# A change to a kernel

A Trainium2 kernel in Tile for eight cores. Each change is traced through the code before it is run; then its result is given, and at the end why.

## The inputs

From the reference program:

~~~python
kernel_name = 'mk_sandwich_d1_jaxref_r4_9d0476'
~~~

The reference program's inputs, by name, type and shape, before any split over the cores:

~~~text
L0_attn_x: bfloat16 [4, 1024, 256]
L0_attn_W_dq: bfloat16 [64, 256]
L0_attn_W_uq: bfloat16 [256, 64]
L0_attn_W_dkv: bfloat16 [64, 256]
L0_attn_W_uk: bfloat16 [256, 64]
L0_attn_W_uv: bfloat16 [256, 64]
L0_attn_W_o: bfloat16 [256, 256]
L0_ffn_Wg: bfloat16 [256, 8]
L0_ffn_gamma: bfloat16 [8, 256]
L0_ffn_beta: bfloat16 [8, 256]
L0_ffn_W1: bfloat16 [8, 256, 1024]
L0_ffn_b1: bfloat16 [8, 1024]
L0_ffn_W2: bfloat16 [8, 1024, 256]
L0_ffn_b2: bfloat16 [8, 256]
~~~

## The kernel

This version passes the check below.

~~~python
import numpy as np
import ml_dtypes
import concourse.bass as bass
from concourse import mybir
F32 = mybir.dt.float32
BF16 = mybir.dt.bfloat16
F16 = mybir.dt.float16
ALU = mybir.AluOpType
ACTF = mybir.ActivationFunctionType
AX = mybir.AxisListType
def input_shard_spec():
    return {"L0_attn_x": (("core_a", "core_b"), None, None)}
def kernel(tc, ins, outs):
    nc = tc.nc
    out = outs[0]
    x = ins["L0_attn_x"]
    NE, D, FF = 8, 256, 1024
    C = 112
    p_idx = np.arange(128)
    ident_np = np.eye(128, dtype=np.float32).astype(ml_dtypes.bfloat16)
    blk_np = np.repeat((p_idx[:, None] // 16 == np.arange(8)[None, :])[:, :, None], 128, axis=2)
    blk_np = blk_np.reshape(128, 1024).astype(np.float16)
    dm = np.zeros((2, 128, 64), np.float32)
    for hh in range(2):
        dm[hh] = np.where(p_idx[:, None] <= 2 * np.arange(64)[None, :] + hh, 0.0, -60000.0)
    dm_np = dm.astype(np.float16)
    tri_np = (p_idx[:, None] < p_idx[None, :]).astype(np.float32)
    pack_np = np.concatenate(
        [tri_np, np.ones((128, 128)), np.tile(np.arange(1, C + 1)[None, :], (128, 1))],
        axis=1,
    ).astype(ml_dtypes.bfloat16)
    dmq_np = np.zeros((2, 128, 1792), np.float32)
    for hh in range(2):
        dmq_np[hh] = np.where(np.arange(1792)[None, :] - 768 <= 2 * p_idx[:, None] + hh, 0.0, -1e30)
    dmq_d = nc.inline_tensor(dmq_np.astype(ml_dtypes.bfloat16), name="c_dmq")
    id_d = nc.inline_tensor(ident_np, name="c_id")
    pack_d = nc.inline_tensor(pack_np, name="c_pack")
    blk_d = nc.inline_tensor(blk_np, name="c_blk")
    dm_d = nc.inline_tensor(dm_np, name="c_dm")
    half = nc.sync.partition_id() % 2
    half_pe = nc.tensor.partition_id() % 2
    with tc.block(schedule_with_timeline_sim=True):
        with (
            tc.sbuf_pool(name="const", bufs=1) as cp,
            tc.sbuf_pool(name="work", bufs=2) as wp,
            tc.sbuf_pool(name="prob", bufs=4) as pp,
            tc.psum_pool(name="ps_s", bufs=2) as ps_s,
            tc.psum_pool(name="ps_o", bufs=1) as ps_o,
            tc.psum_pool(name="ps_m", bufs=3) as ps_m,
        ):
            x_sb = cp.tile([128, 8, 256], BF16, name="x_sb")
            x_own = cp.tile([128, 4, 256], BF16, name="x_own")
            xv = x[0].rearrange("(t p) c -> p t c", p=128)
            nc.sync.dma_start(out=x_sb[:, 0:2, :], in_=xv[:, 0:2, :])
            wdq = cp.tile([64, 256], BF16, name="wdq")
            wdkv = cp.tile([64, 256], BF16, name="wdkv")
            wuq = cp.tile([128, 2, 64], BF16, name="wuq")
            wuk = cp.tile([128, 2, 64], BF16, name="wuk")
            wuv = cp.tile([128, 2, 64], BF16, name="wuv")
            wo = cp.tile([128, 2, 256], BF16, name="wo")
            ident_t = cp.tile([128, 128], BF16, name="ident")
            ident = ident_t[:]
            pack = cp.tile([128, 256 + C], BF16, name="pack")
            tri = pack[:, 0:128]
            ones = pack[:, 128:256]
            iota1 = pack[:, 256 : 256 + C]
            nc.scalar.dma_start(out=ident, in_=id_d[:])
            nc.scalar.dma_start(out=wdkv[:], in_=ins["L0_attn_W_dkv"][:])
            nc.sync.dma_start(out=wdq[:], in_=ins["L0_attn_W_dq"][:])
            nc.scalar.dma_start(out=wuq[:], in_=ins["L0_attn_W_uq"][:].rearrange("(a p) l -> p a l", p=128))
            nc.sync.dma_start(out=wuk[:], in_=ins["L0_attn_W_uk"][:].rearrange("(a p) l -> p a l", p=128))
            blk = cp.tile([128, 8, 128], F16, name="blk")
            nc.scalar.dma_start(out=blk[:], in_=blk_d[:].rearrange("p (i q) -> p i q", i=8))
            nc.sync.dma_start(out=x_sb[:, 2:4, :], in_=xv[:, 2:4, :])
            dmask = cp.tile([128, 64], F16, name="dmask")
            nc.sync.dma_start(out=dmask[:], in_=dm_d[bass.ds(half, 1), :, :].squeeze(0))
            nc.scalar.dma_start(out=wuv[:], in_=ins["L0_attn_W_uv"][:].rearrange("(a p) l -> p a l", p=128))
            nc.scalar.dma_start(out=wo[:], in_=ins["L0_attn_W_o"][:].rearrange("(a p) l -> p a l", p=128))
            nc.sync.dma_start(out=x_sb[:, 4:8, :], in_=xv[:, 4:8, :])
            xo = x[0].rearrange("(j p h) c -> h p j c", p=128, h=2)
            nc.sync.dma_start(out=x_own[:], in_=xo[bass.ds(half, 1), :, :, :].squeeze(0))
            nc.sync.dma_start(out=pack[:], in_=pack_d[:])
            nhalf = cp.tile([128, 8], F32, name="nhalf")
            nc.gpsimd.memset(nhalf[:], -0.5)
            warm = cp.tile([128, 1], F32, name="warm")
            nc.scalar.activation(warm[:], nhalf[:, 0:1], ACTF.Exp)
            wg = cp.tile([128, 2, 8], BF16, name="wg")
            nc.sync.dma_start(out=wg[:], in_=ins["L0_ffn_Wg"][:].rearrange("(a p) e -> p a e", p=128))
            vecs = cp.tile([128, 128], BF16, name="vecs")
            nc.gpsimd.memset(vecs[:], 0.0)
            nc.sync.dma_start(out=vecs[0:16, :], in_=ins["L0_ffn_gamma"][:].rearrange("e (a p) -> (e a) p", p=128))
            nc.sync.dma_start(out=vecs[16:32, :], in_=ins["L0_ffn_beta"][:].rearrange("e (a p) -> (e a) p", p=128))
            nc.sync.dma_start(out=vecs[32:96, :], in_=ins["L0_ffn_b1"][:].rearrange("e (a p) -> (e a) p", p=128))
            nc.sync.dma_start(out=vecs[96:112, :], in_=ins["L0_ffn_b2"][:].rearrange("e (a p) -> (e a) p", p=128))
            w1 = cp.tile([128, NE, 2, FF], BF16, name="w1")
            w2 = cp.tile([128, NE, 8, D], BF16, name="w2")
            for e in range(NE):
                nc.sync.dma_start(out=w1[:, e], in_=ins["L0_ffn_W1"][e].rearrange("(a p) f -> p a f", p=128))
                nc.sync.dma_start(out=w2[:, e], in_=ins["L0_ffn_W2"][e].rearrange("(a p) d -> p a d", p=128))
            ident16 = cp.tile([128, 128], F16, name="ident16")
            nc.scalar.copy(ident16[:], ident)
            v_aug = cp.tile([128, 8, 16, 17], BF16, name="v_aug")
            nc.gpsimd.memset(v_aug[:, :, :, 16:17], 1.0)
            def rpow(dst, src, eps):
                n = src.shape[-1]
                t = wp.tile([128, 8], F32, name="rp_t")
                nc.vector.tensor_scalar(t[:, 0:n], src, eps, None, ALU.add)
                nc.gpsimd.tensor_tensor(dst, t[:, 0:n], nhalf[:, 0:n], ALU.pow)
            wT = cp.tile([128, 2, 128], BF16, name="wT")
            pw = ps_m.tile([128, 2, 128], BF16, tag="m")
            for a in range(2):
                nc.tensor.transpose(pw[:, a, 0:64], wdq[:, a * 128 : (a + 1) * 128], ident[0:64, 0:64])
                nc.tensor.transpose(pw[:, a, 64:128], wdkv[:, a * 128 : (a + 1) * 128], ident[0:64, 0:64])
            nc.scalar.copy(wT[:], pw[:])
            wuqT = cp.tile([64, 2, 128], BF16, name="wuqT")
            pu = ps_m.tile([64, 2, 128], BF16, tag="m")
            for a in range(2):
                nc.tensor.transpose(pu[:, a, :], wuq[:, a, :], ident)
            nc.scalar.copy(wuqT[:], pu[:])
            z16 = cp.tile([64, 64], F16, name="z16")
            pz = ps_m.tile([64, 64], F32, tag="m")
            for a in range(2):
                nc.tensor.matmul(pz[:], lhsT=wuq[:, a, :], rhs=wuk[:, a, :], start=(a == 0), stop=(a == 1))
            nc.scalar.copy(z16[:], pz[:])
            mk = cp.tile([64, 256], F16, name="mk")
            pm = ps_m.tile([64, 256], F32, tag="m")
            nc.tensor.matmul(pm[:], lhsT=z16[:], rhs=wdq[:], start=True, stop=True)
            nc.scalar.copy(mk[:], pm[:])
            woT = cp.tile([128, 2, 256], BF16, name="woT")
            veff = cp.tile([64, 256], F16, name="veff")
            def prep_veff():
                pwo = ps_m.tile([128, 2, 256], BF16, tag="m")
                for a in range(2):
                    for b in range(2):
                        nc.tensor.transpose(pwo[:, a, b * 128 : (b + 1) * 128], wo[:, b, a * 128 : (a + 1) * 128], ident)
                nc.scalar.copy(woT[:], pwo[:])
                pv = ps_m.tile([64, 256], F32, tag="m")
                for a in range(2):
                    nc.tensor.matmul(pv[:], lhsT=wuv[:, a, :], rhs=woT[:, a, :], start=(a == 0), stop=(a == 1))
                nc.scalar.copy(veff[:], pv[:])
            vecT = cp.tile([128, 112], F32, name="vecT")
            b1T = cp.tile([128, 64], BF16, name="b1T")
            nb1 = cp.tile([128, 64], F32, name="nb1")
            def prep_vecs():
                pvt = ps_m.tile([128, 128], BF16, tag="m")
                nc.tensor.transpose(pvt[:], vecs[:], ident)
                nc.vector.tensor_copy(vecT[:], pvt[:, 0:112])
                nc.vector.tensor_copy(b1T[:], pvt[:, 32:96])
                nc.gpsimd.tensor_scalar(nb1[:], vecT[:, 32:96], -1.0, 0.0, ALU.mult, ALU.add)
            kT = cp.tile([128, 2, 1024], F16, name="kT")
            qm_all = cp.tile([128, 4, 2, 8, 128], F16, name="qm_all")
            def prep(j):
                on_act = nc.scalar.copy
                on_dve = nc.vector.tensor_copy
                early = on_act if j < 2 else on_dve
                h = wp.tile([128, 2, 256], F16, name="h")
                mv = wp.tile([128, 2, 2], F32, name="mv")
                rs = wp.tile([128, 2], F32, name="rs")
                for u in range(2):
                    st = wp.tile([128, 6], F32, name="st")
                    nc.vector.bn_stats(out=st[:], in_=x_sb[:, 2 * j + u, :])
                    nc.vector.bn_aggr(out=mv[:, u, :], in_=st[:])
                rpow(rs[:], mv[:, :, 1], 1e-5)
                if j == 0:
                    for u in range(2):
                        nc.vector.tensor_scalar(
                            h[:, u, :], x_sb[:, 2 * j + u, :], mv[:, u, 0:1], rs[:, u : u + 1], ALU.subtract, ALU.mult
                        )
                else:
                    nmr = wp.tile([128, 2], F32, name="nmr")
                    nc.vector.scalar_tensor_tensor(nmr[:], mv[:, :, 0], -1.0, rs[:], ALU.mult, ALU.mult)
                    for u in range(2):
                        nc.gpsimd.tensor_scalar(
                            h[:, u, :], x_sb[:, 2 * j + u, :], rs[:, u : u + 1], nmr[:, u : u + 1], ALU.mult, ALU.add
                        )
                ph = ps_m.tile([128, 2, 256], F16, tag="m")
                for u in range(2):
                    for a in range(2):
                        nc.tensor.transpose(
                            ph[:, a, u * 128 : (u + 1) * 128], h[:, u, a * 128 : (a + 1) * 128], ident16[:]
                        )
                hT = wp.tile([128, 2, 256], F16, name="hT")
                on_dve(hT[:], ph[:])
                pc = ps_m.tile([64, 256], F32, tag="m")
                for a in range(2):
                    nc.tensor.matmul(pc[:], lhsT=wT[:, a, 64:128], rhs=hT[:, a, :], start=(a == 0), stop=(a == 1))
                pa = ps_m.tile([64, 128], F32, tag="m")
                for a in range(2):
                    own = hT[:, a, :].rearrange("p (q h) -> p q h", h=2)[:, :, bass.ds(half_pe, 1)]
                    nc.tensor.matmul(
                        pa[:], lhsT=wT[:, a, 0:64], rhs=own.rearrange("p q h -> p (q h)"), start=(a == 0), stop=(a == 1)
                    )
                ca = wp.tile([64, 256], F16, name="ca")
                on_dve(ca[:], pc[:])
                aq = wp.tile([64, 128], F16, name="aq")
                early(aq[:], pa[:])
                pq = ps_m.tile([128, 2, 128], F32, tag="m")
                for g in range(2):
                    nc.tensor.matmul(pq[:, g, :], lhsT=wuqT[:, g, :], rhs=aq[:], start=True, stop=True)
                pk = ps_m.tile([128, 2, 256], F32, tag="m")
                for g in range(2):
                    nc.tensor.matmul(pk[:, g, :], lhsT=mk[:, g * 128 : (g + 1) * 128], rhs=ca[:], start=True, stop=True)
                qT = wp.tile([128, 2, 128], F16, name="qT")
                on_dve(qT[:], pq[:])
                early(kT[:, 0, j * 256 : (j + 1) * 256], pk[:, 0, :])
                qm = qm_all[:, j]
                for g in range(2):
                    eng = nc.gpsimd if (j > 1 or (j == 1 and g == 1)) else nc.vector
                    eng.tensor_tensor(
                        qm[:, g], qT[:, g, :].unsqueeze(1).to_broadcast([128, 8, 128]), blk[:], ALU.mult
                    )
                    if g == 0:
                        early(kT[:, 1, j * 256 : (j + 1) * 256], pk[:, 1, :])
                if j == 0:
                    prep_veff()
                pvv = ps_m.tile([128, 2, 256], F32, tag="m")
                for u in range(2):
                    nc.tensor.matmul(pvv[:, u, :], lhsT=ca[:, u * 128 : (u + 1) * 128], rhs=veff[:], start=True, stop=True)
                on_act(v_aug[:, 2 * j : 2 * j + 2, :, 0:16], pvv[:].rearrange("p u (h d) -> p u h d", d=16))
            pend = [cp.tile([128, 16, 128], BF16, name=f"pend{i}") for i in range(2)]
            def attention(j, hook=None):
                qm = qm_all[:, j]
                o = ps_o.tile([128, 16, 17], F32, name="o")
                first = [True]
                chunks = [(kb, g) for kb in range(2 * j + 1) for g in range(2)] + [(2 * j + 1, None)]
                def scores(kb, g):
                    s = ps_s.tile([128, 2, 512], F32, name="s")
                    end = g is None
                    masked = kb >= 2 * j
                    for n in range(2):
                        gg = n if end else g
                        rhs = qm[:, gg, :, 64:128] if end else qm[:, gg, 4 * n : 4 * n + 4, :]
                        nc.tensor.matmul(
                            s[:, n, :],
                            lhsT=kT[:, gg, kb * 128 : (kb + 1) * 128],
                            rhs=rhs,
                            start=True,
                            stop=not masked,
                        )
                        if masked:
                            nh = 8 if end else 4
                            dst = s[:, n, :].rearrange("p (i q) -> p i q", i=nh)[:, :, 0:64]
                            nc.tensor.matmul(
                                dst,
                                lhsT=ident16[:],
                                rhs=dmask[:].unsqueeze(1).to_broadcast([128, nh, 64]),
                                start=False,
                                stop=True,
                            )
                    if not end:
                        p = pp.tile([128, 8, 128], BF16, name="p")
                        nc.scalar.activation(
                            p[:], s[:].rearrange("p a (i q) -> p (a i) q", q=128), ACTF.Exp, scale=0.25
                        )
                    else:
                        p = pend[j % 2]
                        nc.scalar.activation(
                            p[:, :, 64:128], s[:].rearrange("p a (i q) -> p (a i) q", q=64), ACTF.Exp, scale=0.25
                        )
                    return p
                def pvmm(kb, g, p, last):
                    heads = range(16) if g is None else range(8 * g, 8 * g + 8)
                    for n, hd in enumerate(heads):
                        nc.tensor.matmul(
                            o[:, hd, :],
                            lhsT=p[:, n, :],
                            rhs=v_aug[:, kb, hd, :],
                            start=first[0],
                            stop=last,
                            skip_group_check=True,
                        )
                        first[0] = False
                prev = None
                for c in chunks:
                    p = scores(*c)
                    if prev is not None:
                        pvmm(*prev, False)
                    if hook is not None:
                        hook()
                    prev = (*c, p)
                pvmm(*prev, True)
                return o
            x1 = cp.tile([128, 4, 256], F32, name="x1")
            sh = cp.tile([128, 4], F32, name="sh")
            xf = cp.tile([128, 4, 256], F32, name="xf")
            xh = cp.tile([128, 4, 256], F16, name="xh")
            cw16 = cp.tile([128, 4, 8], F16, name="cw16")
            mask = cp.tile([128, 4, 8], BF16, name="mask")
            oh = cp.tile([128, 4, NE, C], BF16, name="oh")
            iota8 = cp.tile([128, 8], F32, name="iota8")
            nc.gpsimd.iota(iota8[:], pattern=[[1, 8]], base=0, channel_multiplier=0, allow_small_or_imprecise_dtypes=True)
            rl_all = cp.tile([128, 4, 16], F32, name="rl_all")
            pos_all = cp.tile([128, 4, 8], BF16, name="pos_all")
            etile = cp.tile([128, 1], F32, name="etile")
            nc.gpsimd.memset(etile[:], float(np.e))
            def at(t, j):
                return t[:, j] if isinstance(j, int) else t[:, bass.ds(j, 1)].squeeze(1)
            def post(j, o, fb=None):
                x1j, shj, xoj = at(x1, j), at(sh, j).unsqueeze(1), at(x_own, j)
                if fb is None:
                    rl, xfj, xhj, cwj = rl_all[:, j, :], xf[:, j, :], xh[:, j, :], cw16[:, j, :]
                else:
                    rl, xfj, xhj, cwj = fb
                nc.vector.reciprocal(rl, o[:, :, 16])
                y = wp.tile([128, 16, 16], F32, name="y")
                nc.vector.tensor_tensor(y[:], o[:, :, 0:16], rl.unsqueeze(2).to_broadcast([128, 16, 16]), ALU.mult)
                yf = y[:].rearrange("p h d -> p (h d)")
                st = wp.tile([128, 6], F32, name="st2")
                mv = wp.tile([128, 2], F32, name="mv2")
                rs = wp.tile([128, 1], F32, name="rs2")
                nc.vector.bn_stats(out=st[:], in_=yf)
                nc.vector.bn_aggr(out=mv[:], in_=st[:])
                rpow(rs[:], mv[:, 1:2], 1e-5)
                nc.vector.scalar_tensor_tensor(x1j, yf, rs[:, 0:1], xoj, ALU.mult, ALU.add)
                nc.gpsimd.tensor_tensor(shj, mv[:, 0:1], rs[:], ALU.mult)
                st1 = wp.tile([128, 6], F32, name="st3")
                mv1 = wp.tile([128, 2], F32, name="mv3")
                r1 = wp.tile([128, 1], F32, name="r1")
                nc.vector.bn_stats(out=st1[:], in_=x1j)
                nc.vector.bn_aggr(out=mv1[:], in_=st1[:])
                rpow(r1[:], mv1[:, 1:2], 1e-5)
                nc.vector.tensor_scalar(xfj, x1j, mv1[:, 0:1], r1[:, 0:1], ALU.subtract, ALU.mult)
                vx = wp.tile([128, 1], F32, name="vx")
                nc.vector.tensor_scalar(vx[:], r1[:], r1[:, 0:1], mv1[:, 1:2], ALU.mult, ALU.mult)
                rh = wp.tile([128, 1], F32, name="rh")
                rpow(rh[:], vx[:], 1e-6)
                rinv = wp.tile([128, 1], F32, name="rinv")
                nc.vector.reciprocal(rinv[:], rh[:])
                nc.vector.tensor_scalar(xhj, xfj, rh[:, 0:1], None, ALU.mult)
                px = ps_m.tile([128, 2, 128], F16, tag="m")
                for a in range(2):
                    nc.tensor.transpose(px[:, a, :], xhj[:, a * 128 : (a + 1) * 128], ident16[:])
                xhT = wp.tile([128, 2, 128], F16, name="xhT")
                nc.vector.tensor_copy(xhT[:], px[:])
                pg = ps_m.tile([128, 8], F32, tag="m")
                for a in range(2):
                    nc.tensor.matmul(pg[:], lhsT=xhT[:, a, :], rhs=wg[:, a, :], start=(a == 0), stop=(a == 1))
                top = wp.tile([128, 8], F32, name="top")
                nc.vector.max(out=top[:], in_=pg[:])
                ix = wp.tile([128, 8], mybir.dt.uint32, name="ix")
                nc.vector.max_index(out=ix[:], in_max=top[:], in_values=pg[:])
                ixf = wp.tile([128, 2], F32, name="ixf")
                nc.vector.tensor_copy(ixf[:], ix[:, 0:2])
                dlt = wp.tile([128, 1], F32, name="dlt")
                nc.vector.tensor_scalar(dlt[:], top[:, 1:2], top[:, 0:1], rinv[:, 0:1], ALU.subtract, ALU.mult)
                ex = wp.tile([128, 1], F32, name="ex")
                nc.gpsimd.tensor_tensor(ex[:], etile[:], dlt[:], ALU.pow)
                wts = wp.tile([128, 2], F32, name="wts")
                nc.vector.tensor_scalar(wts[:, 1:2], ex[:], 1.0, None, ALU.add)
                nc.vector.reciprocal(wts[:, 0:1], wts[:, 1:2])
                nc.vector.tensor_tensor(wts[:, 1:2], ex[:], wts[:, 0:1], ALU.mult)
                c1 = wp.tile([128, 8], F32, name="c1")
                nc.vector.tensor_scalar(c1[:], iota8[:], ixf[:, 0:1], wts[:, 0:1], ALU.is_equal, ALU.mult)
                c2 = wp.tile([128, 8], F32, name="c2")
                nc.vector.tensor_scalar(c2[:], iota8[:], ixf[:, 1:2], wts[:, 1:2], ALU.is_equal, ALU.mult)
                nc.vector.tensor_tensor(cwj, c1[:], c2[:], ALU.add)
                if fb is not None:
                    return
                nc.vector.tensor_scalar(mask[:, j, :], cw16[:, j, :], 0.0, None, ALU.is_gt)
                pr = ps_m.tile([128, 8], F32, tag="m")
                nc.tensor.matmul(pr[:], lhsT=tri, rhs=mask[:, j, :], start=True, stop=(j % 2 == 0))
                if j % 2 == 1:
                    nc.tensor.matmul(pr[:], lhsT=ones, rhs=mask[:, j - 1, :], start=False, stop=True)
                pos = pos_all[:, j, :]
                nc.vector.scalar_tensor_tensor(pos, pr[:], 1.0, mask[:, j, :], ALU.add, ALU.mult)
                nc.vector.tensor_tensor(
                    oh[:, j],
                    iota1.unsqueeze(1).to_broadcast([128, NE, C]),
                    pos.unsqueeze(2).to_broadcast([128, NE, C]),
                    ALU.is_equal,
                )
            b2p = cp.tile([8, 256], F16, name="b2p")
            def prep_b2():
                pb = ps_m.tile([128, 2, 8], F32, tag="m")
                for e in range(NE):
                    for a in range(2):
                        for f in range(8):
                            nc.tensor.matmul(
                                pb[:, a, e : e + 1],
                                lhsT=w2[:, e, f, a * 128 : (a + 1) * 128],
                                rhs=b1T[:, 8 * e + f : 8 * e + f + 1],
                                start=(f == 0),
                                stop=(f == 7),
                            )
                bt = wp.tile([128, 2, 8], F16, name="bt")
                nc.vector.tensor_tensor(bt[:], pb[:], vecT[:, 96:112].rearrange("p (e a) -> p a e", a=2), ALU.add)
                pbt = ps_m.tile([8, 256], F16, tag="m")
                for a in range(2):
                    nc.tensor.transpose(pbt[:, a * 128 : (a + 1) * 128], bt[:, a, :], ident16[:])
                nc.vector.tensor_copy(b2p[:], pbt[:])
            acc = cp.tile([128, 4, 256], F32, name="acc")
            outb = cp.tile([128, 4, 256], BF16, name="outb")
            def ffn(j0, late):
                tiles = (j0, j0 + 1)
                def evac_copy(dst, src):
                    if late:
                        nc.scalar.copy(dst, src)
                    else:
                        nc.vector.tensor_copy(dst, src)
                xn = wp.tile([128, 2, NE, C], BF16, name="xn", bufs=1)
                for a in range(2):
                    for hf in range(2):
                        px = ps_m.tile([128, 4, C], F32, tag="m")
                        for n, j in enumerate(tiles):
                            nc.tensor.matmul(
                                px[:],
                                lhsT=xh[:, j, a * 128 : (a + 1) * 128],
                                rhs=oh[:, j, 4 * hf : 4 * hf + 4, :],
                                start=(n == 0),
                                stop=(n == 1),
                            )
                        for i in range(4):
                            e = 4 * hf + i
                            ga = vecT[:, 2 * e + a : 2 * e + a + 1]
                            be = vecT[:, 16 + 2 * e + a : 17 + 2 * e + a]
                            if late and i % 2:
                                nc.scalar.activation(xn[:, a, e, :], px[:, i, :], ACTF.Identity, bias=be, scale=ga)
                            else:
                                nc.vector.tensor_scalar(xn[:, a, e, :], px[:, i, :], ga, be, ALU.mult, ALU.add)
                        yield
                oht = wp.tile([128, 2, NE, 128], BF16, name="oht", bufs=1)
                cwT = wp.tile([8, 2, 128], F16, name="cwT")
                pws = ps_m.tile([128, 8], F32, tag="m")
                for e in range(NE):
                    for n, j in enumerate(tiles):
                        nc.tensor.matmul(
                            pws[0:C, e : e + 1], lhsT=oh[:, j, e, :], rhs=cw16[:, j, e : e + 1], start=(n == 0), stop=(n == 1)
                        )
                wsl = wp.tile([128, 8], F32, name="wsl")
                nc.vector.tensor_copy(wsl[0:C, :], pws[0:C, :])
                for n, j in enumerate(tiles):
                    pt = ps_m.tile([128, NE, 128], BF16, tag="m")
                    for e in range(NE):
                        nc.tensor.transpose(pt[0:C, e, :], oh[:, j, e, :], ident)
                    evac_copy(oht[0:C, n], pt[0:C])
                    pct = ps_m.tile([8, 128], F16, tag="m")
                    nc.tensor.transpose(pct[:], cw16[:, j, :], ident16[:])
                    evac_copy(cwT[:, n, :], pct[:])
                    yield
                eo = wp.tile([128, NE, 256], BF16, name="eo", bufs=1)
                for e in range(NE):
                    hT = wp.tile([128, 8, C], BF16, name="hT_ffn")
                    for hf in range(2):
                        if late:
                            pht = ps_s.tile([128, 2, 512], F32, name="s")
                            ph = pht[:, 0, 0 : 4 * C].rearrange("p (f c) -> p f c", c=C)
                        else:
                            pht = ps_m.tile([128, 4, C], F32, tag="m")
                            ph = pht[:]
                        for i in range(4):
                            f = 4 * hf + i
                            for a in range(2):
                                nc.tensor.matmul(
                                    ph[:, i, :],
                                    lhsT=w1[:, e, a, f * 128 : (f + 1) * 128],
                                    rhs=xn[:, a, e, :],
                                    start=(a == 0),
                                    stop=(a == 1),
                                )
                        nc.vector.tensor_tensor(
                            hT[:, 4 * hf : 4 * hf + 4, :],
                            ph,
                            nb1[:, 8 * e + 4 * hf : 8 * e + 4 * hf + 4].unsqueeze(2).to_broadcast([128, 4, C]),
                            ALU.max,
                        )
                        yield
                    po = ps_m.tile([128, 256], F32, tag="m")
                    for f in range(8):
                        nc.tensor.matmul(
                            po[0:C, :], lhsT=hT[:, f, :], rhs=w2[:, e, f, :], start=(f == 0), stop=(f == 7)
                        )
                    if late:
                        nc.scalar.activation(eo[0:C, e, :], po[0:C, :], ACTF.Copy, scale=wsl[0:C, e : e + 1])
                    else:
                        nc.vector.tensor_scalar(eo[0:C, e, :], po[0:C, :], wsl[0:C, e : e + 1], None, ALU.mult)
                    yield
                for n, j in enumerate(tiles):
                    py = ps_m.tile([128, 256], F32, tag="m")
                    nc.tensor.matmul(py[:], lhsT=cwT[:, n, :], rhs=b2p[:], start=True, stop=False)
                    for e in range(NE):
                        nc.tensor.matmul(
                            py[:], lhsT=oht[0:C, n, e, :], rhs=eo[0:C, e, :], start=False, stop=(e == NE - 1)
                        )
                    nc.vector.tensor_tensor(acc[:, j, :], py[:], xf[:, j, :], ALU.add)
                    yield
            LO, HI = 2.0**-100, 2.0**110
            flag = cp.tile([128, 1], mybir.dt.int32, name="flag")
            acc_fb = cp.tile([128, 2, 256], F32, name="acc_fb")
            def guard():
                ok = wp.tile([128, 96], BF16, name="ok", bufs=1)
                t = wp.tile([128, 64], F32, name="ok_t", bufs=1)
                rl = rl_all[:].rearrange("p j h -> p (j h)")
                nc.vector.tensor_scalar(t[:], rl, 1.0 / HI, None, ALU.is_ge)
                nc.vector.scalar_tensor_tensor(ok[:, 0:64], rl, 1.0 / LO, t[:], ALU.is_le, ALU.mult)
                nc.vector.tensor_scalar(
                    ok[:, 64:96], pos_all[:].rearrange("p j e -> p (j e)"), float(C), None, ALU.is_le
                )
                red = wp.tile([128, 1], BF16, name="ok_red", bufs=1)
                nc.vector.tensor_reduce(red[:], ok[:], AX.X, ALU.min)
                pf = ps_m.tile([128, 1], F32, tag="m")
                nc.tensor.matmul(pf[:], lhsT=ones, rhs=red[:], start=True, stop=True)
                nc.vector.tensor_scalar(flag[:], pf[:], 127.5, None, ALU.is_lt)
                return nc.values_load(flag[0:1, 0:1], min_val=0, max_val=1)
            def fallback():
                dmq = oh[:, 0:2].rearrange("p j e c -> p (j e c)")
                nc.sync.dma_start(out=dmq, in_=dmq_d[bass.ds(half, 1), :, :].squeeze(0))
                sm = x_sb[:].rearrange("p t c -> p (t c)").bitcast(F32)
                p = blk[:].rearrange("p i q -> p (i q)").bitcast(BF16)
                hTf = pend[0][:].rearrange("p (f b) c -> p f (b c)", b=2)[:, :, 0:128]
                qf = qm_all[:].rearrange("p j g i q -> p (j g i) q")
                oS = wp.tile([128, 16, 17], F32, name="oS", bufs=1)
                with tc.For_i(0, 4, 1) as j:
                    with tc.For_i(0, 8, 1) as i:
                        for g in range(2):
                            s = ps_s.tile([128, 1024], F32, name="s")
                            for c0 in (0, 512):
                                nc.tensor.matmul(
                                    s[:, c0 : c0 + 512],
                                    lhsT=qf[:, bass.ds(j * 16 + (g * 8 + i), 1), :].squeeze(1),
                                    rhs=kT[:, g, c0 : c0 + 512],
                                    start=True,
                                    stop=True,
                                )
                            nc.vector.tensor_tensor(sm, s[:], dmq[:, bass.ds(768 - j * 256, 1024)], ALU.add)
                            mx = wp.tile([128, 1], F32, name="mx_fb")
                            nc.vector.tensor_reduce(mx[:], sm, AX.X, ALU.max)
                            nmx = wp.tile([128, 1], F32, name="nmx_fb")
                            nc.vector.tensor_scalar(nmx[:], mx[:], -0.25, None, ALU.mult)
                            nc.scalar.activation(p, sm, ACTF.Exp, bias=nmx[:, 0:1], scale=0.25)
                            ppt = ps_m.tile([128, 8, 128], BF16, tag="m")
                            for b in range(8):
                                nc.tensor.transpose(ppt[:, b, :], p[:, b * 128 : (b + 1) * 128], ident)
                            pT = pp.tile([128, 8, 128], BF16, name="p")
                            nc.vector.tensor_copy(pT[:], ppt[:])
                            oh_ps = ps_m.tile([128, 17], F32, tag="m")
                            for b in range(8):
                                nc.tensor.matmul(
                                    oh_ps[:],
                                    lhsT=pT[:, b, :],
                                    rhs=v_aug[:, b, bass.ds(g * 8 + i, 1), :].squeeze(1),
                                    start=(b == 0),
                                    stop=(b == 7),
                                )
                            nc.vector.tensor_copy(oS[:, bass.ds(g * 8 + i, 1), :].squeeze(1), oh_ps[:])
                    rl = wp.tile([128, 16], F32, name="rl_fb")
                    xff = wp.tile([128, 256], F32, name="fin")
                    xhf = wp.tile([128, 256], F16, name="xh_fb")
                    cwb = wp.tile([128, 8], F16, name="cw_fb")
                    post(j, oS, (rl[:], xff[:], xhf[:], cwb[:]))
                    cwf = wp.tile([128, 8], F32, name="cwf_fb", bufs=1)
                    nc.vector.tensor_copy(cwf[:], cwb[:])
                    pct = ps_m.tile([8, 128], F16, tag="m")
                    nc.tensor.transpose(pct[:], cwb[:], ident16[:])
                    ct = wp.tile([8, 128], F16, name="ct_fb")
                    nc.vector.tensor_copy(ct[:], pct[:])
                    py = ps_m.tile([128, 256], F32, tag="m")
                    nc.tensor.matmul(py[:], lhsT=ct[:], rhs=b2p[:], start=True, stop=True)
                    nc.vector.tensor_tensor(at(acc, j), py[:], xff[:], ALU.add)
                    px = ps_m.tile([128, 2, 128], F16, tag="m")
                    for a in range(2):
                        nc.tensor.transpose(px[:, a, :], xhf[:, a * 128 : (a + 1) * 128], ident16[:])
                    xhT = wp.tile([128, 2, 128], F16, name="xhT")
                    nc.vector.tensor_copy(xhT[:], px[:])
                    with tc.For_i(0, NE, 1) as e:
                        xnf = wp.tile([128, 2, 128], BF16, name="xnf")
                        for a in range(2):
                            ga = vecT[:, bass.ds(2 * e + a, 1)]
                            be = vecT[:, bass.ds(16 + 2 * e + a, 1)]
                            nc.vector.tensor_scalar(xnf[:, a, :], xhT[:, a, :], ga, be, ALU.mult, ALU.add)
                        w1e = w1[:].rearrange("p e a f -> p (e a) f")
                        w2e = w2[:].rearrange("p e f d -> p (e f) d")
                        for f in range(8):
                            ph = ps_m.tile([128, 128], F32, tag="m")
                            for a in range(2):
                                nc.tensor.matmul(
                                    ph[:],
                                    lhsT=w1e[:, bass.ds(2 * e + a, 1), f * 128 : (f + 1) * 128].squeeze(1),
                                    rhs=xnf[:, a, :],
                                    start=(a == 0),
                                    stop=(a == 1),
                                )
                            nc.vector.tensor_scalar(hTf[:, f, :], ph[:], nb1[:, bass.ds(8 * e + f, 1)], None, ALU.max)
                        po = ps_m.tile([128, 256], F32, tag="m")
                        for f in range(8):
                            nc.tensor.matmul(
                                po[:],
                                lhsT=hTf[:, f, :],
                                rhs=w2e[:, bass.ds(8 * e + f, 1), :].squeeze(1),
                                start=(f == 0),
                                stop=(f == 7),
                            )
                        nc.vector.scalar_tensor_tensor(
                            at(acc, j), po[:], cwf[:, bass.ds(e, 1)], at(acc, j), ALU.mult, ALU.add
                        )
                nc.vector.tensor_copy(acc_fb[:], acc[:, 2:4, :])
            def final(j):
                if j >= 2:
                    nc.vector.copy_predicated(
                        out=acc[:, j, :], mask=flag[:].to_broadcast([128, 256]), data=acc_fb[:, j - 2, :]
                    )
                st = wp.tile([128, 6], F32, name="st4")
                mv = wp.tile([128, 2], F32, name="mv4")
                rs = wp.tile([128, 1], F32, name="rs4")
                nc.vector.bn_stats(out=st[:], in_=acc[:, j, :])
                nc.vector.bn_aggr(out=mv[:], in_=st[:])
                rpow(rs[:], mv[:, 1:2], 1e-5)
                t = wp.tile([128, 256], F32, name="fin")
                nc.vector.scalar_tensor_tensor(t[:], acc[:, j, :], rs[:, 0:1], x1[:, j, :], ALU.mult, ALU.add)
                cst = wp.tile([128, 1], F32, name="cst")
                nc.vector.scalar_tensor_tensor(cst[:], mv[:, 0:1], rs[:, 0:1], sh[:, j : j + 1], ALU.mult, ALU.add)
                nc.vector.tensor_scalar(outb[:, j, :], t[:], cst[:, 0:1], None, ALU.subtract)
            ev_tiles = {}
            def exchange(j, n):
                every = cp.tile([128, 8, n * 256], BF16, name=f"every{j}")
                with tc.collective(replica_groups=[list(range(8))], shared_outs=[every[:]], sems=1) as cc:
                    (recv,) = cc.sems
                    cc.remote_dma_broadcast_einops(
                        every[:],
                        outb[:, j : j + n, :].rearrange("p j c -> p (j c)"),
                        remote_sem=recv,
                        repeat="R p f -> S p R f",
                    )
                    cc.wait_inc(recv, 16, acquire=[every[:]])
                ev = every[:].rearrange("p (b h) c -> p b (h c)", h=2)
                ov = out.rearrange("b (j p h) c -> j p b (h c)", p=128, h=2)
                eng = nc.sync if j % 2 == 0 else nc.scalar
                eng.dma_start(out=ov[j], in_=ev)
            prep(0)
            for t in pend:
                nc.gpsimd.memset(t[:, :, 0:64], 0.0)
            prep(1)
            o = attention(0)
            prep(2)
            post(0, o)
            o = attention(1)
            prep(3)
            prep_vecs()
            post(1, o)
            bg = ffn(0, False)
            cnt = [0]
            def hook():
                cnt[0] += 1
                if cnt[0] > 3:
                    for _ in range(2 if cnt[0] % 2 else 1):
                        next(bg, None)
            o2 = attention(2, hook)
            post(2, o2)
            prep_b2()
            o3 = attention(3, hook)
            post(3, o3)
            bad = guard()
            nc.gpsimd.memset(acc_fb[:], 0.0)
            for _ in bg:
                pass
            with tc.If(bad):
                fallback()
            final(0)
            final(1)
            exchange(0, 1)
            exchange(1, 1)
            for _ in ffn(2, True):
                pass
            final(2)
            exchange(2, 1)
            final(3)
            exchange(3, 1)
~~~

## The check

Each version is built for the chip and then run in the instruction-level simulator with its race detector on. The run must end, and the outputs must be finite and agree with the reference within bounds. A version can fail by a data race, a semaphore race, a deadlock, NaN or inf, wrong values, a read of memory that it has not written, or a refusal by the build. The simulator fills memory that was never written with NaN and refuses most reads of bytes that still belong to an earlier tile. Tile gives a tile its slot at its first write; tiles of one tag take their slots in the order in which the code first writes them, while other ready work may be reordered; a deadlock over slots is found when the kernel is built.

## Change 1, to the kernel above

~~~diff
--- before.py
+++ after.py
@@ -140,12 +140,14 @@
                 nc.scalar.copy(veff[:], pv[:])
             vecT = cp.tile([128, 112], F32, name="vecT")
             b1T = cp.tile([128, 64], BF16, name="b1T")
+            gbT = cp.tile([128, 2, 2, 8], F32, name="gbT")
             nb1 = cp.tile([128, 64], F32, name="nb1")
             def prep_vecs():
                 pvt = ps_m.tile([128, 128], BF16, tag="m")
                 nc.tensor.transpose(pvt[:], vecs[:], ident)
                 nc.vector.tensor_copy(vecT[:], pvt[:, 0:112])
                 nc.vector.tensor_copy(b1T[:], pvt[:, 32:96])
+                nc.gpsimd.tensor_copy(gbT[:], vecT[:, 0:32].rearrange("p (n e a) -> p n a e", n=2, a=2))
                 nc.gpsimd.tensor_scalar(nb1[:], vecT[:, 32:96], -1.0, 0.0, ALU.mult, ALU.add)
             kT = cp.tile([128, 2, 1024], F16, name="kT")
             qm_all = cp.tile([128, 4, 2, 8, 128], F16, name="qm_all")
@@ -398,8 +400,8 @@
                     else:
                         nc.vector.tensor_copy(dst, src)
                 xn = wp.tile([128, 2, NE, C], BF16, name="xn", bufs=1)
-                for a in range(2):
-                    for hf in range(2):
+                for hf in range(2):
+                    for a in range(2):
                         px = ps_m.tile([128, 4, C], F32, tag="m")
                         for n, j in enumerate(tiles):
                             nc.tensor.matmul(
@@ -409,14 +411,20 @@
                                 start=(n == 0),
                                 stop=(n == 1),
                             )
-                        for i in range(4):
-                            e = 4 * hf + i
-                            ga = vecT[:, 2 * e + a : 2 * e + a + 1]
-                            be = vecT[:, 16 + 2 * e + a : 17 + 2 * e + a]
-                            if late and i % 2:
+                        if late and hf == 1:
+                            for i in range(4):
+                                e = 4 * hf + i
+                                ga = vecT[:, 2 * e + a : 2 * e + a + 1]
+                                be = vecT[:, 16 + 2 * e + a : 17 + 2 * e + a]
                                 nc.scalar.activation(xn[:, a, e, :], px[:, i, :], ACTF.Identity, bias=be, scale=ga)
-                            else:
-                                nc.vector.tensor_scalar(xn[:, a, e, :], px[:, i, :], ga, be, ALU.mult, ALU.add)
+                        else:
+                            gb = [
+                                gbT[:, n, a, 4 * hf : 4 * hf + 4].unsqueeze(2).to_broadcast([128, 4, C])
+                                for n in range(2)
+                            ]
+                            xg = wp.tile([128, 4, C], F32, name="xg")
+                            nc.vector.tensor_tensor(xg[:], px[:], gb[0], ALU.mult)
+                            nc.gpsimd.tensor_tensor(xn[:, a, 4 * hf : 4 * hf + 4, :], xg[:], gb[1], ALU.add)
                         yield
                 oht = wp.tile([128, 2, NE, 128], BF16, name="oht", bufs=1)
                 cwT = wp.tile([8, 2, 128], F16, name="cwT")
@@ -631,11 +639,12 @@
             prep(1)
             o = attention(0)
             prep(2)
+            prep(3)
             post(0, o)
             o = attention(1)
-            prep(3)
             prep_vecs()
             post(1, o)
+            nc.gpsimd.memset(acc_fb[:], 0.0)
             bg = ffn(0, False)
             cnt = [0]
             def hook():
@@ -645,20 +654,23 @@
                         next(bg, None)
             o2 = attention(2, hook)
             post(2, o2)
+            o3 = attention(3, hook)
             prep_b2()
-            o3 = attention(3, hook)
-            post(3, o3)
-            bad = guard()
-            nc.gpsimd.memset(acc_fb[:], 0.0)
+            with tc.high_priority():
+                post(3, o3)
+                bad = guard()
             for _ in bg:
                 pass
+            late = ffn(2, True)
+            for _ in range(5):
+                next(late)
             with tc.If(bad):
                 fallback()
             final(0)
             final(1)
             exchange(0, 1)
             exchange(1, 1)
-            for _ in ffn(2, True):
+            for _ in late:
                 pass
             final(2)
             exchange(2, 1)
~~~

### Trace

1. The diff in order.
 - `gbT` [128,2,2,8] F32 is a new const tile, filled on GpSimd in `prep_vecs` from `vecT[:, 0:32]`.
 - The `xn` loops in `ffn` swap to hf outside and a inside. The evacuation becomes a Vector multiply into `xg` (new work tag, two slots) and a GpSimd add into `xn`, or four ScalarE activations when late and hf == 1.
 - `prep(3)` moves ahead of `post(0, o)`.
 - The `acc_fb` memset moves ahead of `bg = ffn(0, False)`.
 - `o3 = attention(3, hook)` now precedes `prep_b2()`.
 - `post(3, o3)` and `guard()` go under high priority.
 - Five trips of `late = ffn(2, True)` run before `tc.If(bad)`; the rest run after `exchange(0, 1)` and `exchange(1, 1)`.

2. `gbT`. `vecs` rows 0..15 are gamma as (e a) and rows 16..31 are beta. Column 16n + 2e + a of `vecT` goes to `gbT[:, n, a, e]` under `"p (n e a) -> p n a e"`. For n=1, e=7, a=1 the column is 16+14+1 = 31, the old `be` column. The copy reads SBUF `vecT`, written by the Vector copy above it, and Tile tracks that dependency. `prep_vecs` is traced before `ffn(0, False)`, so the writer precedes its readers.

3. The new evacuation. `px` is [128,4,112] F32, 1792 bytes, within one 2 KiB bank. `nc.vector.tensor_tensor(xg[:], px[:], gb[0], ALU.mult)` has one PSUM input and one SBUF input, and the Trainium skill's PSUM page allows a Vector instruction one PSUM tensor input. The GpSimd add reads `xg` and `gbT`, both in SBUF, and writes `xn` in SBUF. That satisfies the ban on GpSimd in PSUM. Shapes agree at [128,4,C]. `xg` takes 2 × 1792 = 3584 bytes and `gbT` 128; the growth is small.

4. Loop swap. Trips are (hf,a) = (0,0), (0,1), (1,0), (1,1). Each writes `xn[:, a, 4*hf:4*hf+4, :]`, so all sixteen slices are covered once, and readers come only in the expert segments after four yields.

5. `prep(3)` ahead of `post(0, o)`. It reads `x_sb` tiles 6 and 7, loaded by DMA earlier, and writes its own parts of `kT`, `qm_all[:, 3]` and `v_aug`. Attention 0 reads only kb 0 and 1. `o` is in a separate pool, so waiting on `post(0)` holds no `ps_m` slot. Closed.

6. `acc_fb` memset. It is a const tile, now written earlier; the next accesses are the copy at the end of `fallback()` and `copy_predicated` in `final`. The order of writer and readers is unchanged.

7. Who writes `b2p` before its first read? The only writer is `nc.vector.tensor_copy(b2p[:], pbt[:])` in `prep_b2`. One reader is in the tail of `ffn`: `nc.tensor.matmul(py[:], lhsT=cwT[:, n, :], rhs=b2p[:], start=True, stop=False)`. Does the tail of `bg` run inside `attention(3, hook)`, now ahead of `prep_b2()`? The segments and hook calls must be counted.

8. Segments of `ffn(0, False)`: 4 for `xn`, 2 for `oht`, 8 × (2 + 1) = 24 for experts, 2 for `py`. Total 32 yields, with `py` in segments 31 and 32.

9. Hook calls. The chunk count is 2(2j+1) + 1, which is 11 for j=2 and 15 for j=3, 26 calls in all. Nothing advances for cnt 1..3. From cnt 4, an even count advances one and an odd count two.
 - After attention 2 (cnt 4..11): four evens give 4 and four odds give 8, so 12 segments.
 - After cnt 23: evens 4..22 are ten, odds 5..23 are ten, so 10 + 20 = 30 segments; all experts are traced.
 - At cnt 24: segment 31 runs, the `py` matmul for tile 0.
 - At cnt 25: segment 32 runs, then the generator ends.
 Both fall inside attention 3, whose last call is cnt 26.

10. In the old order, `prep_b2()` followed `post(2, o2)`, when only 12 segments had been traced, so `b2p` was written before segment 31. In the new order `o3 = attention(3, hook)` comes first and both `py` groups are traced with no earlier write of `b2p`. Could Tile reorder `prep_b2` before them? It tracks dependencies in trace order: the later write is a write after read of `b2p` and is placed behind the matmuls, if it can be scheduled at all. `b2p` is a bufs=1 const tile that gets its slot at its first write, so at segment 31 the tile has no written contents. Its tag has no prior writer that could lend valid bytes.

11. What is met there? The matmul takes `rhs=b2p[:]`, [8,256] F16, none of it written under that name. This is a read of unwritten memory on every schedule. If the bytes were read, NaN would enter `py`, then `acc[:, 0:2, :]` and the outputs; the read itself comes first.

12. The late generator ahead of the `If`. Five trips cover four `xn` segments and `oht` for n=0, using `oh[:, 2]`, `oh[:, 3]`, `xh` and `cw16`. `fallback()` overwrites `oh[:, 0:2]`, `x_sb`, `blk` and `pend[0]`, none of which late trips need. The tiles held across the branch are `xn`, `oht`, `cwT` and `wsl`, whose tags `fallback()` does not use. The `ps_m` tiles of those trips are evacuated before each yield. `oht` and `xn` have one slot each, freed once `bg` has finished, which is traced earlier. Closed.

13. High priority for `post(3, o3)` and `guard()`. Tile still adds dependencies on `rl_all` and `pos_all`, written by all four `post` calls. Priority alters the choice among ready work, and true data edges stay in force.

14. Weighing. Steps 2 to 6, 12 and 13 turn up no fault. Steps 7 to 11 find a certain one: both `py` groups of the first `ffn` read `b2p` before `prep_b2` has written it, whatever the engine timing. The forecast is a read of never-written memory; NaN in the output would be its consequence.

Verdict before the run: it reads memory that it has not written, or goes out of bounds (chance of passing: 3 in 100).

### Result

The version read memory that it had not written, or went out of bounds.

~~~text
concourse.bass_interp.WorkerFailure: Worker process crashed during simulation: 1 (exit code 1), 2 (exit code 1), 3 (exit code 1), 4 (exit code 1), 5 (exit code 1), 6 (exit code 1), 7 (exit code 1), 8 (exit code 1)
Worker 1 raised RuntimeError: Attempt to read data for sbuf tensor b2p_221 (id: 51) accessed memory that's uninitialized
(The other workers' errors are in this exception's `raised`, and on stderr.)
~~~

## Trying a fix

Steps 9 and 10 found it: `b2p_221` in the message is `b2p`, which the `py` matmuls at hook calls 24 and 25 read before `prep_b2()` is traced. The repair must put its writer first; the swap of `prep_b2()` and `attention(3, hook)` is the faulty line.

~~~diff
--- before.py
+++ after.py
@@ -655,6 +655,6 @@
             o2 = attention(2, hook)
             post(2, o2)
+            prep_b2()
             o3 = attention(3, hook)
-            prep_b2()
             with tc.high_priority():
                 post(3, o3)
~~~

With `prep_b2()` traced after 12 of the 32 segments, segments 31 and 32 depend on the copy into `b2p`, and so does `fallback()`. Its inputs `b1T`, `vecT` and `w2` are already written, and no tile is added. The remaining risk is a fault that the early stop hid, in the five late trips before the `If` or in the high-priority block; the code shows none there, so a pass is likely. Chance of passing: 88 in 100.

The patched version passed the check.

The run confirms that `b2p` is written before its reads and shows no second fault; the patched version was not run on a chip. The patch cures the fault. It gives up one part of the change, the place of `prep_b2()` after attention 3; the other hunks stand, though no run tested any of them alone. By the code, calling `prep_b2()` once from `hook` before call 24 advances `bg` would also put the write first (not run).

## Why change 1 failed

The case turns on trace order: in straight code like this, Tile does not by itself make a read wait for a write traced later, so a tile must be written before it is read in program order. The check fails a read of memory that was not written, and the message names `b2p` as that memory. Before the change, `prep_b2()` stood directly behind `post(2, o2)`, and that protected the reads. A chip would be harmed too, by the code: the first `py` groups would multiply by whatever bytes lay there, so outputs of tiles 0 and 1 would be wrong (not run).

The trace in hindsight. The forecast was right, by the real cause. Step 9 decided it, and its counts hold, as do the 32 segments of step 8. The message settles the question of step 7. Beyond the build, which found no deadlock over slots, it settles nothing about steps 12 and 13, since the run ended at the read, but the patched version keeps the early late trips and the high priority, and it passed. Step 11's path of NaN into the outputs was not run. No step rested on left-out lines.

To carry over. When a call that prepares a tile is moved past code that advances a background generator, count the generator's segments against the hook calls and check that the tile's only writer is still traced before the first segment that reads it.
